# A change to a kernel

A Trainium2 kernel in Tile. Each change is traced through the code before it is run; then its result is given, and at the end why.

## The inputs

From the reference program:

~~~python
kernel_name = 'mk_seq_postln_d2_jaxref_r4_9bc4da'
~~~

The reference program's inputs, by name, type and shape:

~~~text
L0_attn_data: float32 [4, 1024, 1024]
L0_attn_weight: float32 [1024, 1024]
L0_attn_mask: int32 [1024, 1024]
L0_ffn_weight: float32 [1024, 1024]
L0_ffn_bias: float32 [1024]
L0_ffn_lora_A: float32 [3, 16, 1024]
L0_ffn_lora_B: float32 [3, 1024, 16]
L0_ffn_lora_start_indices: int32 [4]
L1_attn_Win: float32 [128, 1024]
L1_attn_bin: float32 [128]
L1_attn_ln1_w: float32 [4, 128]
L1_attn_ln1_b: float32 [4, 128]
L1_attn_phz_re: float32 [4, 128]
L1_attn_phz_im: float32 [4, 128]
L1_attn_lc_re: float32 [4, 128]
L1_attn_lc_im: float32 [4, 128]
L1_attn_sc_lin: float32 [4, 128]
L1_attn_ln2_w: float32 [4, 128]
L1_attn_ln2_b: float32 [4, 128]
L1_attn_W1: float32 [4, 512, 128]
L1_attn_b1: float32 [4, 512]
L1_attn_W2: float32 [4, 128, 512]
L1_attn_b2: float32 [4, 128]
L1_attn_lnl_w: float32 [128]
L1_attn_lnl_b: float32 [128]
L1_attn_Wout: float32 [1024, 128]
L1_attn_bout: float32 [1024]
L1_ffn_W: float32 [1024, 1024]
L1_ffn_b: float32 [1024]
L1_ffn_A: float32 [8, 16, 1024]
L1_ffn_B: float32 [8, 1024, 16]
L1_ffn_router_W: float32 [8, 1024]
L1_ffn_router_b: float32 [8]
~~~

## The kernel

This version passes the check below. Parts that the changes do not touch are left out, as marked.

~~~python
from contextlib import ExitStack
import concourse.bass as bass
import concourse.tile as tile
from concourse import mybir
from concourse._compat import with_exitstack
from concourse.bass import ds
from concourse.masks import make_identity
F32 = mybir.dt.float32
I32 = mybir.dt.int32
AF = mybir.ActivationFunctionType
ALU = mybir.AluOpType
AX = mybir.AxisListType
PSUM = bass.MemoryType.PSUM
P = 128
NB = 4
S = 1024
D = 1024
NT = NB * S // P
TB = S // P
KC = D // P
HF = 512
BLK = 32
N_LORA, R0 = 3, 16
N_EXP, R1 = 8, 16
LORA_SCALE0 = 1.0
LORA_SCALE1 = 2.0
Q_START, Q_STOP = 179, S - 1
DEPTH, DIM, DFF = 4, 128, 512
FC = DFF // P
EPS = 1e-5
U = 512
NU = NB * S // U
_NAMES = ["ln1_w", "ln1_b", "phz_re", "phz_im", "lc_re", "lc_im", "sc_lin", "ln2_w", "ln2_b", "b2"]
COL = {n: i * DEPTH for i, n in enumerate(_NAMES)}
# ... lines 35 to 38 left out
NCOL = COL["bin"] + 3
@with_exitstack
def block_kernel(
# ... lines 42 to 56 left out
    wout_d: bass.AP,
    bout_d: bass.AP,
    w3_d: bass.AP,
    bias3_d: bass.AP,
    a3_d: bass.AP,
    b3_d: bass.AP,
    rw_d: bass.AP,
    rb_d: bass.AP,
    out_d: bass.AP,
):
    nc = tc.nc
    V, A, G, T = nc.vector, nc.scalar, nc.gpsimd, nc.tensor
    NR0 = N_LORA * R0
    NR1 = N_EXP * R1
    const = ctx.enter_context(tc.tile_pool(name="const", bufs=1))
    small = ctx.enter_context(tc.tile_pool(name="small", bufs=2))
    sb = ctx.enter_context(tc.tile_pool(name="sb", bufs=1))
    def dram(name, shape):
        return tc.dram_tile(shape, F32, name=name)
    a0_s = dram("a0_s", [KC, P, KC, P])
    a1_s = dram("a1_s", [KC, P, D])
    a3_s = dram("a3_s", [KC, P, D])
    lo_s = [dram(f"lo{i}_s", [P, D]) for i in range(4)]
    win_s = dram("win_s", [P, KC, DIM])
    wout_s = dram("wout_s", [P, D])
    bias3_s = dram("bias3_s", [1, D])
# ... lines 83 to 88 stand in the diff
    ones = const.tile([P, P], F32, name="ones")
    G.memset(ones, 1.0)
    cen = const.tile([P, P], F32, name="cen")
    V.tensor_scalar(cen, ident, -1.0 / DIM, None, ALU.add)
    avg_d = const.tile([P, 32], F32, name="avg_d")
    G.memset(avg_d, 1.0 / D)
    avg_c = const.tile([P, 32], F32, name="avg_c")
    G.memset(avg_c, 1.0 / DIM)
    eps = const.tile([P, 1], F32, name="eps")
    G.memset(eps, EPS)
    par = const.tile([P, NCOL], F32, name="par")
    nc.sync.dma_start(par, par_d)
    def col(name, i=0):
        return par[:, COL[name] + i : COL[name] + i + 1]
    def cols(name, n=DEPTH):
        return par[:, COL[name] : COL[name] + n]
    rad = const.tile([P, DEPTH], F32, name="rad")
    g1i = const.tile([P, DEPTH], F32, name="g1i")
    g2i = const.tile([P, DEPTH], F32, name="g2i")
    b1c = const.tile([P, DEPTH * FC], F32, name="b1c")
    b2c = const.tile([P, DEPTH], F32, name="b2c")
    binc = const.tile([P, 1], F32, name="binc")
    bias1c = const.tile([P, KC], F32, name="bias1c")
    boutc = const.tile([P, KC], F32, name="boutc")
    csc = const.tile([P, DEPTH, P], F32, name="csc")
    sel = const.tile([NR0, NB], F32, name="sel")
    own = const.tile([P, N_EXP], F32, name="own")
    rw = const.tile([P, KC, N_EXP], F32, name="rw")
    rb = const.tile([P, N_EXP], F32, name="rb")
    def big(name, shape, tag, bufs):
        return sb.tile(shape, F32, name=name, tag=tag, bufs=bufs)
    def half_tile(name):
        return big(name, [P, U], "act", 16)
    def c4(name):
        return big(name, [P, D], "c4", 3)
    def w1_tile(c):
        return big(f"w1_{c}", [P, D], "w1", 8)
    def w3_tile(c):
        return big(f"w3_{c}", [P, D], "w3", 8)
    def z4_tile():
        return big("z4", [P, D], "z4", 2)
    def centre_rows(w, n, out=None):
        out = w if out is None else out
        rs = small.tile([P, 1], F32, name="crow", tag="crow", bufs=4)
        k = w.shape[0]
        A.activation(w, w, AF.Identity, accum_out=rs[:k])
        V.tensor_scalar(rs[:k], rs[:k], 1.0 / n, None, ALU.mult)
        V.tensor_scalar(out, w, rs[:k], None, ALU.subtract)
    def rstd_rows(pool, sums, n, avg, tag):
        seg = n // 4
        ps = pool.tile([P, S // 4], F32, name="var", tag=tag)
        for j in range(4):
            T.matmul(
                ps[ds(32 * j, 32), :seg], lhsT=avg, rhs=sums[:, ds(j * seg, seg)],
                start=True, stop=True, tile_position=(0, 32 * j),
            )
        sd = small.tile([P, S // 4], F32, name="sd", tag=tag, bufs=1)
        A.activation(sd[:, :seg], ps[:, :seg], AF.Sqrt, bias=eps)
        V.reciprocal(sd[:, :seg], sd[:, :seg])
        return sd, seg
    def spread(dst, sd, seg):
        for j in range(4):
            G.partition_broadcast(
# ... lines 152 to 161 stand in the diff
            G.memset(blocks[ds(i * BLK, BLK), ds(i * BLK, BLK)], 1.0)
        def load_xT(g):
            xs = []
            for c in range(KC):
                x = big("xT", [P, U // P, P], "xT", KC)
                nc.sync.dma_start(
                    x, xT_d[ds(g * (U // P), U // P), :, c, :].rearrange("t p n -> p t n")
                )
                xs.append(x.rearrange("p t n -> p (t n)"))
            return xs
        xT = []
        for c in range(KC):
            mk = sb.tile([P, D], I32, name="mk", tag="c4", bufs=3)
            nc.sync.dma_start(mk, mask_d[ds(c * P, P), :])
            w = w3_tile(c)
            nc.sync.dma_start(w, w0_d[ds(c * P, P), :])
            x = big("xT", [P, U // P, P], "xT", KC)
            nc.sync.dma_start(x, xT_d[ds(0, U // P), :, c, :].rearrange("t p n -> p t n"))
# ... lines 180 to 186 stand in the diff
            w3d = w.rearrange("p (n j) -> p n j", j=BLK)
            V.tensor_tensor(w3d, w3d, keep.to_broadcast([P, D // BLK, BLK]), ALU.mult)
            V.tensor_tensor(w[:, ds(c * P, P)], w[:, ds(c * P, P)], ident, ALU.add)
            centre_rows(w, D)
            nc.sync.dma_start(
                a0_s[:, :, c, :].rearrange("o p n -> p o n"),
                w.rearrange("p (o n) -> p o n", n=P),
            )
            w0.append(w)
        first = [psm.tile([P, U], F32, name="first", tag="first") for _ in range(6)]
        for c in range(KC):
            for o in range(6):
                T.matmul(
# ... lines 200 to 206 stand in the diff
            A.copy(z, ps)
            if o == 0:
                A.activation(ssum, ps, AF.Square)
            else:
                sq = big("sq", [P, U], "sq", 2)
                A.activation(sq, ps, AF.Square)
# ... lines 213 to 427 stand in the diff
            tc.add_manual_dep(
                ins.ins, last_pe[0].ins.name,
                mybir.DependencyInfo(
                    mybir.DependencyClass.NoSync, mybir.DependencyReason.DATA
                ),
                reason="dense order",
            )
        last_pe[0] = ins
    def product(lhs, rhs, n):
        ps = mmp.tile([P, U], F32, name="mm", tag="mm")
        for c in range(n):
            ins = T.matmul(ps, lhsT=lhs(c), rhs=rhs(c), start=(c == 0), stop=(c == n - 1))
            if c == 0:
                in_turn(ins)
        return ps
    def norm_rows(ssum):
        rs = big("rs", [P, U], "rs", 3)
        sd, seg = rstd_rows(stp, ssum, U, avg_d, "sd")
        spread(rs, sd, seg)
        return rs
    def stage0(g):
        if g == 0:
            ssum, z = ssum0, z1
            xs, todo = xT, (6, 7)
        else:
            xs, todo = load_xT(g), range(KC)
            ssum, z = big("ssum", [P, U], "ssum", 2), []
        for o in todo:
            if g < 2:
                w = lambda c: w0[c][:, ds(o * P, P)]
            else:
                wo = big("a0", [P, KC, P], "a0", 2)
                nc.sync.dma_start(wo, a0_s[o])
# ... lines 461 to 467 stand in the diff
        V.tensor_scalar(b[:n, :], b[:n, :], gate, None, ALU.mult)
        for c in range(KC):
            for j in range(2):
                ps = product(
                    lambda _: aT[:n, ds(c * P, P)], lambda _: b[:n, ds(j * HF, HF)], 1
                )
                V.tensor_tensor(
                    ws[c][:, ds(j * HF, HF)], ws[c][:, ds(j * HF, HF)], ps, ALU.add
                )
    def load_w(tile_of, src):
        ws = []
        for c in range(KC):
            w = tile_of(c)
            nc.sync.dma_start(w, src[c])
            ws.append(w)
        return ws
    def finish_ln(z, ssum, bias):
        rs = norm_rows(ssum)
        for c in range(KC):
            V.scalar_tensor_tensor(z[c], z[c], bias[:, c : c + 1], rs, ALU.add, ALU.mult)
    def square_in(c, z, bias, ssum):
        b = bias[:, c : c + 1]
        if c == 0:
            A.activation(ssum, z, AF.Square, bias=b)
        else:
            sq = big("sq", [P, U], "sq", 2)
            A.activation(sq, z, AF.Square, bias=b)
            V.tensor_tensor(ssum, ssum, sq, ALU.add)
    def stage1(g, z, rs, w1, h):
        ssum, z2 = big("ssum", [P, U], "ssum", 2), []
        for o in range(KC):
            ps = product(lambda c: w1[c][:, ds(o * P, P)], lambda c: z[c], KC)
            y = half_tile("z2")
            V.tensor_tensor(y, ps, rs, ALU.mult)
            square_in(o, y, bias1c, ssum)
            z2.append(y)
        finish_ln(z2, ssum, bias1c)
        win = c4("win")
        nc.sync.dma_start(win, win_s.rearrange("p c n -> p (c n)"))
        for c in range(KC):
            nc.sync.dma_start(x2_s[g][c], z2[c])
        ps = product(lambda c: win[:, ds(c * DIM, DIM)], lambda c: z2[c], KC)
        A.activation(h[:, ds((g % 2) * U, U)], ps, AF.Identity, bias=binc)
    def leave(g, h):
        wo = c4("wout")
        nc.sync.dma_start(wo, wout_s)
        ssum, z = big("ssum", [P, U], "ssum", 2), []
        for o in range(KC):
            xr = big("x2r", [P, U], "x2r", 2)
            nc.sync.dma_start(xr, x2_s[g][o])
            ps = product(
                lambda _: wo[:, ds(o * P, P)], lambda _: h[:, ds((g % 2) * U, U)], 1
            )
            y = half_tile("x3")
            V.tensor_tensor(y, ps, xr, ALU.add)
# ... lines 523 to 538 stand in the diff
        lg = stp.tile([P, N_EXP], F32, name="lg", tag="sd")
        for c in range(KC):
            qr = small.tile([P, P], F32, name="qr", tag="qr")
            V.tensor_scalar(qr, ones, q[:, c : c + 1], None, ALU.mult)
            T.matmul(lg, lhsT=qr, rhs=rw[:, c, :], start=(c == 0), stop=(c == KC - 1))
        e = small.tile([P, N_EXP], F32, name="e", tag="e")
        V.tensor_tensor(e, lg, rb, ALU.add)
        mx = small.tile([P, 1], F32, name="mx", tag="mx")
        V.tensor_reduce(mx, e, AX.X, ALU.max)
        V.tensor_scalar(e, e, mx, None, ALU.subtract)
        A.activation(e, e, AF.Exp)
        tot = small.tile([P, 1], F32, name="tot", tag="tot")
        V.tensor_reduce(tot, e, AX.X, ALU.add)
        V.reciprocal(tot, tot)
        V.tensor_tensor(e, e, own, ALU.mult)
        mine = small.tile([P, 1], F32, name="mine", tag="mine")
        V.tensor_reduce(mine, e, AX.X, ALU.add)
# ... lines 556 to 562 stand in the diff
            z = z4_tile()
            st = small.tile([P, 2], F32, name="st4", tag="st4", bufs=4)
            for j in range(2):
                js = ds(j * HF, HF)
                ps = product(
                    lambda c: xs[c][:, ds(t * P, P)], lambda c: w3[c][:, js], KC
                )
                V.tensor_tensor(z[:, js], ps, bias[:, js], ALU.add)
                sq = big("sq", [P, U], "sq", 2)
                A.activation(sq, z[:, js], AF.Square, accum_out=st[:, j : j + 1])
            r = small.tile([P, 1], F32, name="r4", tag="r4", bufs=4)
            V.tensor_scalar(st[:, 1:2], st[:, 1:2], 1.0 / D, EPS, ALU.mult, ALU.add)
            A.activation(r, st[:, 0:1], AF.Sqrt, bias=st[:, 1:2], scale=1.0 / D)
            V.reciprocal(r, r)
            V.tensor_scalar(z, z, r, None, ALU.mult)
            nc.sync.dma_start(out_d[ds(g * U + t * P, P), :], z)
    def channel_rs(h):
        sq = big("csq", [P, S], "t", 3)
        A.activation(sq, h, AF.Square)
        sd, seg = rstd_rows(stp, sq, S, avg_c, "sc")
        rs = big("crs", [P, S], "t", 3)
        spread(rs, sd, seg)
        return rs
    def sequence(h):
        for l in range(DEPTH):
            ct, sn = big("ct", [P, S], "ct", 1), big("sn", [P, S], "sn", 1)
            nc.sync.dma_start(ct, ct_s[l])
            nc.sync.dma_start(sn, sn_s[l])
            mw = big("mw", [P, 2 * DFF], "mw", 1)
            nc.sync.dma_start(mw, mw_s[l])
            y = channel_rs(h)
            V.tensor_tensor(y, h, y, ALU.mult)
            A.activation(y, y, AF.Silu, bias=col("ln1_b", l), scale=col("ln1_w", l))
            u = big("u", [P, S], "t", 3)
            decay = rad[:, l : l + 1].to_broadcast([P, S])
            V.tensor_tensor(u, ct, y, ALU.mult)
            V.tensor_tensor_scan(u, decay, u, g1i[:, l : l + 1], ALU.mult, ALU.add)
            V.tensor_tensor(y, sn, y, ALU.mult)
            V.tensor_tensor_scan(y, decay, y, g2i[:, l : l + 1], ALU.mult, ALU.add)
            V.tensor_tensor(u, ct, u, ALU.mult)
            V.tensor_tensor(y, sn, y, ALU.mult)
            V.tensor_tensor(u, u, y, ALU.add)
            for j in range(2):
                js = ds(j * HF, HF)
                cv = ap2.tile([P, HF], F32, name="cv", tag="a")
                T.matmul(cv, lhsT=csc[:, l, :], rhs=u[:, js], start=True, stop=True)
                V.tensor_tensor(h[:, js], h[:, js], cv, ALU.add)
            y = channel_rs(h)
            V.tensor_tensor(y, h, y, ALU.mult)
            for j in range(2):
                js = ds(j * HF, HF)
                o2 = accp.tile([P, HF], F32, name="o2", tag="o2")
                for f in range(FC):
                    a = ap2.tile([P, HF], F32, name="a_ps", tag="a")
                    T.matmul(a, lhsT=mw[:, ds(f * P, P)], rhs=y[:, js], start=True, stop=True)
                    s = big("a_sb", [P, HF], "a_sb", 3)
                    A.activation(s, a, AF.Silu, bias=b1c[:, l * FC + f : l * FC + f + 1])
                    T.matmul(
                        o2, lhsT=mw[:, ds(DFF + f * DIM, DIM)], rhs=s,
                        start=(f == 0), stop=(f == FC - 1),
                    )
                V.scalar_tensor_tensor(
                    h[:, js], o2, b2c[:, l : l + 1], h[:, js], ALU.add, ALU.add
# ... lines 626 to 653 stand in the diff
    def chunked(w):
        return w.reshape(w.shape[0], KC, P).transpose(2, 1, 0)
    x = g["L0_attn_data"].reshape(NB * S, D)
    p = {k[len("L1_attn_"):]: v for k, v in g.items() if k.startswith("L1_attn_")}
    par = [p[n].T for n in _NAMES]
    par.append(p["b1"].reshape(DEPTH * FC, P).T)
    par += [p[n].reshape(DIM, 1) for n in ("bin", "lnl_w", "lnl_b")]
    arrays = {
        "x": x,
        "xT": x.reshape(NT, P, KC, P).transpose(0, 3, 2, 1),
        "w0": g["L0_attn_weight"].T,
        "mask": g["L0_attn_mask"].T,
        "w1": g["L0_ffn_weight"].T,
        "bias1": g["L0_ffn_bias"].reshape(1, D),
        "a1": chunked(g["L0_ffn_lora_A"].reshape(N_LORA * R0, D)),
        "b1": g["L0_ffn_lora_B"].transpose(0, 2, 1).reshape(N_LORA * R0, D),
        "starts": g["L0_ffn_lora_start_indices"].reshape(1, 4),
        "win": chunked(p["Win"]),
        "par": np.concatenate(par, axis=1),
        "mw1": p["W1"].transpose(0, 2, 1),
        "mw2": p["W2"].reshape(DEPTH, DIM, FC, P).transpose(0, 3, 2, 1),
        "wout": p["Wout"].T,
        "bout": p["bout"].reshape(1, D),
        "w3": g["L1_ffn_W"].T,
        "bias3": g["L1_ffn_b"].reshape(1, D),
        "a3": chunked(g["L1_ffn_A"].reshape(N_EXP * R1, D)),
# ... lines 680 to 684 left out
def kernel(**inputs):
# ... lines 686 to 689 left out
    args = [
        nc.dram_tensor(n, a.shape, mybir.dt.from_np(a.dtype), kind="ExternalInput").ap()
        for n, a in arrays.items()
    ]
    args.append(nc.dram_tensor("out_0_dram", (NB * S, D), F32, kind="ExternalOutput").ap())
# ... lines 695 to 698 left out
~~~

## The check

Each version is built for the chip and then run in the instruction-level simulator with its race detector on. The run must end, and the outputs must be finite and agree with the reference within bounds. A version can fail by a data race, a semaphore race, a deadlock, NaN or inf, wrong values, a read of memory that it has not written, or a refusal by the build. The simulator fills memory that was never written with NaN and refuses most reads of bytes that still belong to an earlier tile. Tile gives a tile its slot at its first write; tiles of one tag take their slots in the order in which the code first writes them, while other ready work may be reordered; a deadlock over slots is found when the kernel is built.

## Change 1, to the kernel above

~~~diff
--- before.py
+++ after.py
@@ -83,6 +83,7 @@
     mw_s = [dram(f"mw{l}_s", [P, 2 * DFF]) for l in range(DEPTH)]
     ct_s = [dram(f"ct{l}_s", [P, S]) for l in range(DEPTH)]
     sn_s = [dram(f"sn{l}_s", [P, S]) for l in range(DEPTH)]
+    x3_s = [[dram(f"x3_{g}_{c}_s", [P, U]) for c in range(KC)] for g in range(NU)]
     x2_s = [[dram(f"x2_{g}_{c}_s", [P, U]) for c in range(KC)] for g in range(NU)]
     ident = const.tile([P, P], F32, name="ident")
     make_identity(nc, ident)
@@ -152,10 +153,8 @@
                 dst[:, ds(j * seg, seg)], sd[32 * j : 32 * j + 1, :seg], channels=P
             )
     w0 = []
-    with (
-        tc.tile_pool(name="ps_0", bufs=2, space=PSUM) as ps0,
-        tc.tile_pool(name="ps_m", bufs=6, space=PSUM) as psm,
-    ):
+    stp = ctx.enter_context(tc.tile_pool(name="ps_st", bufs=1, space=PSUM))
+    with tc.tile_pool(name="ps_m", bufs=6, space=PSUM) as psm:
         blocks = const.tile([P, P], F32, name="blocks")
         G.memset(blocks, 0.0)
         for i in range(P // BLK):
@@ -180,7 +179,7 @@
             xT.append(x.rearrange("p t n -> p (t n)"))
             rows = small.tile([P, D // BLK], F32, name="rows", tag="rows")
             V.tensor_reduce(rows, mk.rearrange("p (n j) -> p n j", j=BLK), AX.X, ALU.add)
-            sums = ps0.tile([P, D // BLK], F32, name="sums", tag="ps0")
+            sums = stp.tile([P, D // BLK], F32, name="sums", tag=("sd", "sc")[c % 2])
             T.matmul(sums, lhsT=blocks, rhs=rows, start=True, stop=True)
             keep = small.tile([P, D // BLK, 1], F32, name="keep", tag="keep")
             V.tensor_scalar(keep.rearrange("p n j -> p (n j)"), sums, 0.0, None, ALU.is_gt)
@@ -200,7 +199,6 @@
                     first[o], lhsT=w0[c][:, ds(o * P, P)], rhs=xT[c],
                     start=(c == 0), stop=(c == KC - 1),
                 )
-        prepare = lambda: None
         ssum0 = big("ssum", [P, U], "ssum", 2)
         def evict0(o, ps, ssum):
             z = half_tile("z1")
@@ -213,215 +211,34 @@
                 V.tensor_tensor(ssum, ssum, sq, ALU.add)
             return z
         z1 = [evict0(o, first[o], ssum0) for o in range(6)]
-        def prep_weight(dst, tile_of, src):
-            ws = []
-            for c in range(KC):
-                w = tile_of(c)
-                nc.sync.dma_start(w, src[ds(c * P, P), :])
-                V.tensor_tensor(w[:, ds(c * P, P)], w[:, ds(c * P, P)], ident, ALU.add)
-                centre_rows(w, D)
-                nc.sync.dma_start(dst[c], w)
-                ws.append(w)
-            return ws
-        w1 = prep_weight(a1_s, w1_tile, w1_d)
-        def prep_lora(a_d, b_d, ka, kb, n):
-            at = c4("at_raw")
-            a = at[:, : KC * n].rearrange("p (c n) -> p c n", n=n)
-            nc.sync.dma_start(a, a_d)
-            aT = c4("aT")
-            for g in range(2):
-                tp = ps0.tile([P, HF], F32, name="aTp", tag="ps0")
-                for c in range(4):
-                    T.transpose(tp[:n, ds(c * P, P)], a[:, 4 * g + c, :], ident)
-                A.copy(aT[:n, ds(g * HF, HF)], tp[:n, :])
-            nc.sync.dma_start(lo_s[ka][:n, :], aT[:n, :])
-            b = c4("b_raw")
-            nc.sync.dma_start(b[:n, :], b_d)
-            centre_rows(b[:n, :], D)
-            nc.sync.dma_start(lo_s[kb][:n, :], b[:n, :])
-        prep_lora(a1_d, b1_d, 0, 1, NR0)
-        starts = small.tile([NR0, 4], I32, name="starts", bufs=1)
-        nc.sync.dma_start(starts, start_d.partition_broadcast(NR0))
-        startf = small.tile([NR0, 4], F32, name="startf", bufs=1)
-        V.tensor_copy(startf, starts)
-        need = small.tile([NR0, 1], F32, name="need", bufs=1)
-        G.memset(need, 2.0)
-        for n in range(1, N_LORA):
-            G.affine_select(
-                out=need, in_=need, compare_op=ALU.is_ge, fill=2.0 + n,
-                base=n * R0 - 1, pattern=[[0, 1]], channel_multiplier=-1,
-            )
-        for b in range(NB):
-            le = small.tile([NR0, 4], F32, name="le")
-            V.tensor_scalar(le, startf, float(b), None, ALU.is_le)
-            cnt = small.tile([NR0, 1], F32, name="cnt")
-            V.tensor_reduce(cnt, le, AX.X, ALU.add)
-            V.tensor_scalar(
-                sel[:, b : b + 1], cnt, need, LORA_SCALE0, ALU.is_equal, ALU.mult
-            )
-        braw = small.tile([2 * KC, P], F32, name="braw", bufs=1)
-        nc.sync.dma_start(braw[:KC, :], bias1_d.rearrange("o (c p) -> (o c) p", p=P))
-        nc.sync.dma_start(braw[KC:, :], bout_d.rearrange("o (c p) -> (o c) p", p=P))
-        btp = ps0.tile([P, 2 * KC], F32, name="btp", tag="ps0")
-        T.transpose(btp, braw, ident[: 2 * KC, : 2 * KC])
-        bcol = small.tile([P, 2 * KC], F32, name="bcol", bufs=1)
-        V.tensor_copy(bcol, btp)
-        def centre_cols(dst, src):
-            tot = ps0.tile([P, KC], F32, name="tot", tag="ps0")
-            T.matmul(tot, lhsT=ones, rhs=src, start=True, stop=True)
-            m = small.tile([P, 1], F32, name="mcol")
-            V.tensor_reduce(m, tot, AX.X, ALU.add)
-            V.tensor_scalar(m, m, 1.0 / D, None, ALU.mult)
-            V.tensor_scalar(dst, src, m, None, ALU.subtract)
-        centre_cols(bias1c, bcol[:, :KC])
-        win = c4("win_raw")
-        win3 = win.rearrange("p (c n) -> p c n", n=DIM)
-        nc.sync.dma_start(win3, win_d)
-        wr = small.tile([P, KC, 1], F32, name="wr", bufs=1)
-        V.tensor_reduce(wr.rearrange("p c o -> p (c o)"), win3, AX.X, ALU.add)
-        V.tensor_scalar(wr, wr, 1.0 / DIM, None, ALU.mult)
-        V.tensor_tensor(win3, win3, wr.to_broadcast([P, KC, DIM]), ALU.subtract)
-        nc.sync.dma_start(win_s, win3)
-        for dst, src, n in ((binc, cols("bin", 1), 1), (b2c, cols("b2"), DEPTH)):
-            cp = ps0.tile([P, DEPTH], F32, name="cp", tag="ps0")
-            T.matmul(cp[:, :n], lhsT=cen, rhs=src, start=True, stop=True)
-            V.tensor_copy(dst, cp[:, :n])
-        for l in range(DEPTH):
-            V.tensor_scalar(csc[:, l, :], cen, col("sc_lin", l), None, ALU.mult)
-            mw = c4("mw_raw")
-            nc.sync.dma_start(mw[:, :DFF], mw1_d[l])
-            bp = ps0.tile([P, FC], F32, name="bp", tag="ps0")
-            for f in range(FC):
-                T.matmul(
-                    bp[:, f : f + 1], lhsT=mw[:, ds(f * P, P)], rhs=col("ln2_b", l),
-                    start=True, stop=True,
-                )
-            V.tensor_tensor(
-                b1c[:, ds(l * FC, FC)], par[:, ds(COL["b1"] + l * FC, FC)], bp, ALU.add
-            )
-            V.tensor_scalar(mw[:, :DFF], mw[:, :DFF], col("ln2_w", l), None, ALU.mult)
-            m2 = mw[:, DFF:].rearrange("p (f n) -> p f n", n=DIM)
-            nc.sync.dma_start(m2, mw2_d[l])
-            mr = small.tile([P, FC, 1], F32, name="mr")
-            V.tensor_reduce(mr.rearrange("p f o -> p (f o)"), m2, AX.X, ALU.add)
-            V.tensor_scalar(mr, mr, 1.0 / DIM, None, ALU.mult)
-            V.tensor_tensor(m2, m2, mr.to_broadcast([P, FC, DIM]), ALU.subtract)
-            nc.sync.dma_start(mw_s[l], mw)
-        wo = c4("wout_raw")
-        nc.sync.dma_start(wo, wout_d)
-        op = ps0.tile([P, KC], F32, name="op", tag="ps0")
-        for c in range(KC):
-            T.matmul(
-                op[:, c : c + 1], lhsT=wo[:, ds(c * P, P)], rhs=col("lnl_b"),
-                start=True, stop=True,
-            )
-        V.tensor_tensor(bcol[:, KC:], bcol[:, KC:], op, ALU.add)
-        centre_cols(boutc, bcol[:, KC:])
-        V.tensor_scalar(wo, wo, col("lnl_w"), None, ALU.mult)
-        centre_rows(wo, D)
-        nc.sync.dma_start(wout_s, wo)
-        NLV = 10
-        pc = small.tile([P, NLV, DEPTH], F32, name="pc", bufs=1)
-        ps = small.tile([P, NLV, DEPTH], F32, name="ps", bufs=1)
-        def new(tag, bufs=None):
-            return small.tile([P, DEPTH], F32, name=tag, tag=tag, bufs=bufs)
-        re, im = cols("phz_re"), cols("phz_im")
-        m, t0, t1 = new("m", 1), new("t0"), new("t1")
-        V.tensor_scalar(t0, re, -1.0, None, ALU.mult)
-        V.tensor_tensor(m, re, t0, ALU.max)
-        V.tensor_tensor(m, m, im, ALU.max)
-        V.tensor_scalar(t1, im, -1.0, None, ALU.mult)
-        V.tensor_tensor(m, m, t1, ALU.max)
-        ms, a, b = new("ms", 1), new("a", 1), new("b", 1)
-        V.tensor_scalar(ms, m, 1e-30, None, ALU.max)
-        V.reciprocal(ms, ms)
-        V.tensor_tensor(a, re, ms, ALU.mult)
-        V.tensor_tensor(b, im, ms, ALU.mult)
-        def sumsq(dst, u, v):
-            w = new("sq4")
-            V.tensor_tensor(dst, u, u, ALU.mult)
-            V.tensor_tensor(w, v, v, ALU.mult)
-            V.tensor_tensor(dst, dst, w, ALU.add)
-        q, z, nrm, inv = new("q4", 1), new("z", 1), new("nrm", 1), new("inv", 1)
-        sumsq(q, a, b)
-        V.tensor_scalar(z, q, 1e-20, None, ALU.is_lt)
-        V.tensor_tensor(a, a, z, ALU.add)
-        V.tensor_tensor(q, q, z, ALU.add)
-        A.activation(nrm, q, AF.Sqrt)
-        V.reciprocal(inv, nrm)
-        V.tensor_tensor(inv, inv, q, ALU.mult)
-        V.tensor_tensor(nrm, nrm, inv, ALU.add)
-        V.tensor_scalar(nrm, nrm, 0.5, None, ALU.mult)
-        V.reciprocal(inv, nrm)
-        V.tensor_tensor(pc[:, 0, :], a, inv, ALU.mult)
-        V.tensor_tensor(ps[:, 0, :], b, inv, ALU.mult)
-        V.tensor_tensor(nrm, nrm, m, ALU.mult)
-        A.activation(rad, nrm, AF.Tanh)
-        def unit(c, s):
-            f = new("f")
-            sumsq(f, c, s)
-            V.tensor_scalar(f, f, -0.5, 1.5, ALU.mult, ALU.add)
-            V.tensor_tensor(c, c, f, ALU.mult)
-            V.tensor_tensor(s, s, f, ALU.mult)
-        unit(pc[:, 0, :], ps[:, 0, :])
-        for k in range(1, NLV):
-            c0, s0, c1, s1 = pc[:, k - 1, :], ps[:, k - 1, :], pc[:, k, :], ps[:, k, :]
-            w, v = new("w"), new("v")
-            V.tensor_tensor(w, s0, s0, ALU.mult)
-            V.tensor_tensor(v, c0, c0, ALU.mult)
-            V.tensor_tensor(c1, v, w, ALU.subtract)
-            V.scalar_tensor_tensor(s1, c0, 2.0, s0, ALU.mult, ALU.mult)
-            unit(c1, s1)
-        w, v = new("w"), new("v")
-        V.tensor_tensor(w, pc[:, 0, :], cols("lc_re"), ALU.mult)
-        V.tensor_tensor(v, ps[:, 0, :], cols("lc_im"), ALU.mult)
-        V.tensor_tensor(g1i, w, v, ALU.subtract)
-        w, v = new("w"), new("v")
-        V.tensor_tensor(w, pc[:, 0, :], cols("lc_im"), ALU.mult)
-        V.tensor_tensor(v, ps[:, 0, :], cols("lc_re"), ALU.mult)
-        V.tensor_tensor(w, w, v, ALU.add)
-        V.tensor_scalar(g2i, w, -1.0, None, ALU.mult)
-        for l in range(DEPTH):
-            ct, sn = big("ct", [P, S], "ct", 1), big("sn", [P, S], "sn", 1)
-            V.memset(ct[:, 0:1], 1.0)
-            V.memset(sn[:, 0:1], 0.0)
-            for k in range(NLV):
-                n = 1 << k
-                ck, sk = pc[:, k, l : l + 1], ps[:, k, l : l + 1]
-                lo, hi = ds(0, n), ds(n, n)
-                w1t = big("w1t", [P, S], "t", 3)
-                V.tensor_scalar(w1t[:, :n], sn[:, lo], sk, None, ALU.mult)
-                V.scalar_tensor_tensor(
-                    ct[:, hi], ct[:, lo], ck, w1t[:, :n], ALU.mult, ALU.subtract
-                )
-                w2t = big("w2t", [P, S], "t", 3)
-                V.tensor_scalar(w2t[:, :n], ct[:, lo], sk, None, ALU.mult)
-                V.scalar_tensor_tensor(
-                    sn[:, hi], sn[:, lo], ck, w2t[:, :n], ALU.mult, ALU.add
-                )
-            nc.sync.dma_start(ct_s[l], ct)
-            nc.sync.dma_start(sn_s[l], sn)
-        G.memset(own, 1.0)
-        G.affine_select(
-            out=own, in_=own, compare_op=ALU.is_ge, fill=0.0,
-            base=0, pattern=[[-R1, N_EXP]], channel_multiplier=1,
-        )
-        G.affine_select(
-            out=own, in_=own, compare_op=ALU.is_ge, fill=0.0,
-            base=R1 - 1, pattern=[[R1, N_EXP]], channel_multiplier=-1,
-        )
-        nc.sync.dma_start(rw, rw_d)
-        nc.sync.dma_start(rb, rb_d.partition_broadcast(P))
-        prep_lora(a3_d, b3_d, 2, 3, NR1)
-        b3r = c4("b3r")[:1, :]
-        nc.sync.dma_start(b3r, bias3_d)
-        centre_rows(b3r, D)
-        nc.sync.dma_start(bias3_s, b3r)
-        prep_weight(a3_s, lambda c: z4_tile(), w3_d)
     mmp = ctx.enter_context(tc.tile_pool(name="ps_mm", bufs=3, space=PSUM))
-    stp = ctx.enter_context(tc.tile_pool(name="ps_st", bufs=1, space=PSUM))
     accp = ctx.enter_context(tc.tile_pool(name="ps_acc", bufs=1, space=PSUM))
     ap2 = ctx.enter_context(tc.tile_pool(name="ps_a", bufs=2, space=PSUM))
+    def prep_weight(dst, tile_of, src):
+        ws = []
+        for c in range(KC):
+            w = tile_of(c)
+            nc.sync.dma_start(w, src[ds(c * P, P), :])
+            V.tensor_tensor(w[:, ds(c * P, P)], w[:, ds(c * P, P)], ident, ALU.add)
+            centre_rows(w, D)
+            nc.sync.dma_start(dst[c], w)
+            ws.append(w)
+        return ws
+    def prep_lora(a_d, b_d, ka, kb, n):
+        at = c4("at_raw")
+        a = at[:, : KC * n].rearrange("p (c n) -> p c n", n=n)
+        nc.sync.dma_start(a, a_d)
+        aT = c4("aT")
+        for g in range(2):
+            tp = stp.tile([P, HF], F32, name="aTp", tag="sd")
+            for c in range(4):
+                T.transpose(tp[:n, ds(c * P, P)], a[:, 4 * g + c, :], ident)
+            A.copy(aT[:n, ds(g * HF, HF)], tp[:n, :])
+        nc.sync.dma_start(lo_s[ka][:n, :], aT[:n, :])
+        b = c4("b_raw")
+        nc.sync.dma_start(b[:n, :], b_d)
+        centre_rows(b[:n, :], D)
+        nc.sync.dma_start(lo_s[kb][:n, :], b[:n, :])
     last_pe = [None]
     def in_turn(ins):
         if last_pe[0] is not None:
@@ -461,7 +278,7 @@
                 w = lambda c: wo[:, c, :]
             z.append(evict0(o, product(w, lambda c: xs[c], KC), ssum))
         return z, norm_rows(ssum)
-    def merge(ws, base, ka, kb, n, gate):
+    def merge(ws, ka, kb, n, gate):
         aT, b = c4("aT"), c4("b")
         nc.sync.dma_start(aT[:n, :], lo_s[ka][:n, :])
         nc.sync.dma_start(b[:n, :], lo_s[kb][:n, :])
@@ -523,16 +340,17 @@
             square_in(o, y, boutc, ssum)
             z.append(y)
         finish_ln(z, ssum, boutc)
-        return z
-    def route(xs):
-        qs = small.tile([P, 2, KC], F32, name="qs", tag="qs")
-        for k, (lo, hi) in enumerate(((Q_START, U), (0, Q_STOP - U))):
-            for c in range(KC):
-                junk = big("sq", [P, U], "sq", 2)
-                A.activation(
-                    junk[:, lo:hi], xs[k][c][:, lo:hi], AF.Identity,
-                    accum_out=qs[:, k, c : c + 1],
-                )
+        if g % 2 == 0:
+            qs[g // 2] = small.tile([P, 2, KC], F32, name="qs", tag="qs")
+        lo, hi = ((Q_START, U), (0, Q_STOP - U))[g % 2]
+        for c in range(KC):
+            nc.sync.dma_start(x3_s[g][c], z[c])
+            junk = big("sq", [P, U], "sq", 2)
+            A.activation(
+                junk[:, lo:hi], z[c][:, lo:hi], AF.Identity,
+                accum_out=qs[g // 2][:, g % 2, c : c + 1],
+            )
+    def route(qs):
         q = small.tile([P, KC], F32, name="q", tag="q")
         V.tensor_tensor(q, qs[:, 0, :], qs[:, 1, :], ALU.add)
         V.tensor_scalar(q, q, 1.0 / (Q_STOP - Q_START), None, ALU.mult)
@@ -556,7 +374,12 @@
         g = small.tile([P, 1], F32, name="gate", tag="gate")
         V.tensor_scalar(g, mine, tot, LORA_SCALE1, ALU.mult, ALU.mult)
         return g
-    def stage3(g, xs, w3):
+    def stage3(g, w3):
+        xs = []
+        for c in range(KC):
+            x = half_tile("x3")
+            nc.sync.dma_start(x, x3_s[g][c])
+            xs.append(x)
         bias = c4("bias3")
         nc.sync.dma_start(bias, bias3_s.partition_broadcast(P))
         for t in range(U // P):
@@ -626,28 +449,237 @@
                 )
         y = channel_rs(h)
         V.tensor_tensor(h, h, y, ALU.mult)
-    hs = {}
-    def enter_pair(b, w1):
+    hs, gates, w3s = {}, {}, {}
+    qs = {}
+    def enter(g, w1):
+        z, rs = stage0(g)
+        stage1(g, z, rs, w1, hs[g // 2])
+    def first_of(b, w1):
         hs[b] = big(f"h{b}", [P, S], "h", 2)
-        merge(w1, None, 0, 1, NR0, sel[:, b : b + 1])
-        for g in (2 * b, 2 * b + 1):
-            z, rs = stage0(g)
-            stage1(g, z, rs, w1, hs[b])
-    def leave_pair(b):
-        xs = [leave(2 * b + k, hs[b]) for k in range(2)]
-        gate = route(xs)
-        w3 = load_w(w3_tile, a3_s)
-        merge(w3, None, 2, 3, NR1, gate)
-        for k in range(2):
-            stage3(2 * b + k, xs[k], w3)
-    enter_pair(0, w1)
+        merge(w1, 0, 1, NR0, sel[:, b : b + 1])
+    def gated(b, tile_of):
+        w3 = load_w(tile_of, a3_s)
+        merge(w3, 2, 3, NR1, route(qs[b]))
+        return w3
+    w1 = prep_weight(a1_s, w1_tile, w1_d)
+    prep_lora(a1_d, b1_d, 0, 1, NR0)
+    starts = small.tile([NR0, 4], I32, name="starts", bufs=1)
+    nc.sync.dma_start(starts, start_d.partition_broadcast(NR0))
+    startf = small.tile([NR0, 4], F32, name="startf", bufs=1)
+    V.tensor_copy(startf, starts)
+    need = small.tile([NR0, 1], F32, name="need", bufs=1)
+    G.memset(need, 2.0)
+    for n in range(1, N_LORA):
+        G.affine_select(
+            out=need, in_=need, compare_op=ALU.is_ge, fill=2.0 + n,
+            base=n * R0 - 1, pattern=[[0, 1]], channel_multiplier=-1,
+        )
     for b in range(NB):
-        sequence(hs[b])
-        if b > 0:
-            leave_pair(b - 1)
-        if b + 1 < NB:
-            enter_pair(b + 1, load_w(w1_tile, a1_s))
-    leave_pair(NB - 1)
+        le = small.tile([NR0, 4], F32, name="le")
+        V.tensor_scalar(le, startf, float(b), None, ALU.is_le)
+        cnt = small.tile([NR0, 1], F32, name="cnt")
+        V.tensor_reduce(cnt, le, AX.X, ALU.add)
+        V.tensor_scalar(
+            sel[:, b : b + 1], cnt, need, LORA_SCALE0, ALU.is_equal, ALU.mult
+        )
+    braw = small.tile([2 * KC, P], F32, name="braw", bufs=1)
+    nc.sync.dma_start(braw[:KC, :], bias1_d.rearrange("o (c p) -> (o c) p", p=P))
+    nc.sync.dma_start(braw[KC:, :], bout_d.rearrange("o (c p) -> (o c) p", p=P))
+    btp = stp.tile([P, 2 * KC], F32, name="btp", tag="sd")
+    T.transpose(btp, braw, ident[: 2 * KC, : 2 * KC])
+    bcol = small.tile([P, 2 * KC], F32, name="bcol", bufs=1)
+    V.tensor_copy(bcol, btp)
+    def centre_cols(dst, src):
+        tot = stp.tile([P, KC], F32, name="tot", tag="sd")
+        T.matmul(tot, lhsT=ones, rhs=src, start=True, stop=True)
+        m = small.tile([P, 1], F32, name="mcol")
+        V.tensor_reduce(m, tot, AX.X, ALU.add)
+        V.tensor_scalar(m, m, 1.0 / D, None, ALU.mult)
+        V.tensor_scalar(dst, src, m, None, ALU.subtract)
+    centre_cols(bias1c, bcol[:, :KC])
+    win = c4("win_raw")
+    win3 = win.rearrange("p (c n) -> p c n", n=DIM)
+    nc.sync.dma_start(win3, win_d)
+    wr = small.tile([P, KC, 1], F32, name="wr", bufs=1)
+    V.tensor_reduce(wr.rearrange("p c o -> p (c o)"), win3, AX.X, ALU.add)
+    V.tensor_scalar(wr, wr, 1.0 / DIM, None, ALU.mult)
+    V.tensor_tensor(win3, win3, wr.to_broadcast([P, KC, DIM]), ALU.subtract)
+    nc.sync.dma_start(win_s, win3)
+    for dst, src, n in ((binc, cols("bin", 1), 1), (b2c, cols("b2"), DEPTH)):
+        cp = stp.tile([P, DEPTH], F32, name="cp", tag="sd")
+        T.matmul(cp[:, :n], lhsT=cen, rhs=src, start=True, stop=True)
+        V.tensor_copy(dst, cp[:, :n])
+    first_of(0, w1)
+    enter(0, w1)
+    for l in range(DEPTH):
+        V.tensor_scalar(csc[:, l, :], cen, col("sc_lin", l), None, ALU.mult)
+        mw = c4("mw_raw")
+        nc.sync.dma_start(mw[:, :DFF], mw1_d[l])
+        bp = stp.tile([P, FC], F32, name="bp", tag="sd")
+        for f in range(FC):
+            T.matmul(
+                bp[:, f : f + 1], lhsT=mw[:, ds(f * P, P)], rhs=col("ln2_b", l),
+                start=True, stop=True,
+            )
+        V.tensor_tensor(
+            b1c[:, ds(l * FC, FC)], par[:, ds(COL["b1"] + l * FC, FC)], bp, ALU.add
+        )
+        V.tensor_scalar(mw[:, :DFF], mw[:, :DFF], col("ln2_w", l), None, ALU.mult)
+        m2 = mw[:, DFF:].rearrange("p (f n) -> p f n", n=DIM)
+        nc.sync.dma_start(m2, mw2_d[l])
+        mr = small.tile([P, FC, 1], F32, name="mr")
+        V.tensor_reduce(mr.rearrange("p f o -> p (f o)"), m2, AX.X, ALU.add)
+        V.tensor_scalar(mr, mr, 1.0 / DIM, None, ALU.mult)
+        V.tensor_tensor(m2, m2, mr.to_broadcast([P, FC, DIM]), ALU.subtract)
+        nc.sync.dma_start(mw_s[l], mw)
+    wo = c4("wout_raw")
+    nc.sync.dma_start(wo, wout_d)
+    op = stp.tile([P, KC], F32, name="op", tag="sd")
+    for c in range(KC):
+        T.matmul(
+            op[:, c : c + 1], lhsT=wo[:, ds(c * P, P)], rhs=col("lnl_b"),
+            start=True, stop=True,
+        )
+    V.tensor_tensor(bcol[:, KC:], bcol[:, KC:], op, ALU.add)
+    centre_cols(boutc, bcol[:, KC:])
+    V.tensor_scalar(wo, wo, col("lnl_w"), None, ALU.mult)
+    centre_rows(wo, D)
+    nc.sync.dma_start(wout_s, wo)
+    NLV = 10
+    pc = small.tile([P, NLV, DEPTH], F32, name="pc", bufs=1)
+    ps = small.tile([P, NLV, DEPTH], F32, name="ps", bufs=1)
+    def new(tag, bufs=None):
+        return small.tile([P, DEPTH], F32, name=tag, tag=tag, bufs=bufs)
+    re, im = cols("phz_re"), cols("phz_im")
+    m, t0, t1 = new("m", 1), new("t0"), new("t1")
+    V.tensor_scalar(t0, re, -1.0, None, ALU.mult)
+    V.tensor_tensor(m, re, t0, ALU.max)
+    V.tensor_tensor(m, m, im, ALU.max)
+    V.tensor_scalar(t1, im, -1.0, None, ALU.mult)
+    V.tensor_tensor(m, m, t1, ALU.max)
+    ms, a, b = new("ms", 1), new("a", 1), new("b", 1)
+    V.tensor_scalar(ms, m, 1e-30, None, ALU.max)
+    V.reciprocal(ms, ms)
+    V.tensor_tensor(a, re, ms, ALU.mult)
+    V.tensor_tensor(b, im, ms, ALU.mult)
+    def sumsq(dst, u, v):
+        w = new("sq4")
+        V.tensor_tensor(dst, u, u, ALU.mult)
+        V.tensor_tensor(w, v, v, ALU.mult)
+        V.tensor_tensor(dst, dst, w, ALU.add)
+    q, z, nrm, inv = new("q4", 1), new("z", 1), new("nrm", 1), new("inv", 1)
+    sumsq(q, a, b)
+    V.tensor_scalar(z, q, 1e-20, None, ALU.is_lt)
+    V.tensor_tensor(a, a, z, ALU.add)
+    V.tensor_tensor(q, q, z, ALU.add)
+    A.activation(nrm, q, AF.Sqrt)
+    V.reciprocal(inv, nrm)
+    V.tensor_tensor(inv, inv, q, ALU.mult)
+    V.tensor_tensor(nrm, nrm, inv, ALU.add)
+    V.tensor_scalar(nrm, nrm, 0.5, None, ALU.mult)
+    V.reciprocal(inv, nrm)
+    V.tensor_tensor(pc[:, 0, :], a, inv, ALU.mult)
+    V.tensor_tensor(ps[:, 0, :], b, inv, ALU.mult)
+    V.tensor_tensor(nrm, nrm, m, ALU.mult)
+    A.activation(rad, nrm, AF.Tanh)
+    def unit(c, s):
+        f = new("f")
+        sumsq(f, c, s)
+        V.tensor_scalar(f, f, -0.5, 1.5, ALU.mult, ALU.add)
+        V.tensor_tensor(c, c, f, ALU.mult)
+        V.tensor_tensor(s, s, f, ALU.mult)
+    unit(pc[:, 0, :], ps[:, 0, :])
+    for k in range(1, NLV):
+        c0, s0, c1, s1 = pc[:, k - 1, :], ps[:, k - 1, :], pc[:, k, :], ps[:, k, :]
+        w, v = new("w"), new("v")
+        V.tensor_tensor(w, s0, s0, ALU.mult)
+        V.tensor_tensor(v, c0, c0, ALU.mult)
+        V.tensor_tensor(c1, v, w, ALU.subtract)
+        V.scalar_tensor_tensor(s1, c0, 2.0, s0, ALU.mult, ALU.mult)
+        unit(c1, s1)
+    w, v = new("w"), new("v")
+    V.tensor_tensor(w, pc[:, 0, :], cols("lc_re"), ALU.mult)
+    V.tensor_tensor(v, ps[:, 0, :], cols("lc_im"), ALU.mult)
+    V.tensor_tensor(g1i, w, v, ALU.subtract)
+    w, v = new("w"), new("v")
+    V.tensor_tensor(w, pc[:, 0, :], cols("lc_im"), ALU.mult)
+    V.tensor_tensor(v, ps[:, 0, :], cols("lc_re"), ALU.mult)
+    V.tensor_tensor(w, w, v, ALU.add)
+    V.tensor_scalar(g2i, w, -1.0, None, ALU.mult)
+    for l in range(DEPTH):
+        ct, sn = big("ct", [P, S], "ct", 1), big("sn", [P, S], "sn", 1)
+        V.memset(ct[:, 0:1], 1.0)
+        V.memset(sn[:, 0:1], 0.0)
+        for k in range(NLV):
+            n = 1 << k
+            ck, sk = pc[:, k, l : l + 1], ps[:, k, l : l + 1]
+            lo, hi = ds(0, n), ds(n, n)
+            w1t = big("w1t", [P, S], "t", 3)
+            V.tensor_scalar(w1t[:, :n], sn[:, lo], sk, None, ALU.mult)
+            V.scalar_tensor_tensor(
+                ct[:, hi], ct[:, lo], ck, w1t[:, :n], ALU.mult, ALU.subtract
+            )
+            w2t = big("w2t", [P, S], "t", 3)
+            V.tensor_scalar(w2t[:, :n], ct[:, lo], sk, None, ALU.mult)
+            V.scalar_tensor_tensor(
+                sn[:, hi], sn[:, lo], ck, w2t[:, :n], ALU.mult, ALU.add
+            )
+        nc.sync.dma_start(ct_s[l], ct)
+        nc.sync.dma_start(sn_s[l], sn)
+    G.memset(own, 1.0)
+    G.affine_select(
+        out=own, in_=own, compare_op=ALU.is_ge, fill=0.0,
+        base=0, pattern=[[-R1, N_EXP]], channel_multiplier=1,
+    )
+    G.affine_select(
+        out=own, in_=own, compare_op=ALU.is_ge, fill=0.0,
+        base=R1 - 1, pattern=[[R1, N_EXP]], channel_multiplier=-1,
+    )
+    nc.sync.dma_start(rw, rw_d)
+    nc.sync.dma_start(rb, rb_d.partition_broadcast(P))
+    enter(1, w1)
+    sequence(hs[0])
+    prep_lora(a3_d, b3_d, 2, 3, NR1)
+    b3r = c4("b3r")[:1, :]
+    nc.sync.dma_start(b3r, bias3_d)
+    centre_rows(b3r, D)
+    nc.sync.dma_start(bias3_s, b3r)
+    prep_weight(a3_s, lambda c: z4_tile(), w3_d)
+    w1 = load_w(w1_tile, a1_s)
+    first_of(1, w1)
+    enter(2, w1)
+    enter(3, w1)
+    sequence(hs[1])
+    w1 = load_w(w1_tile, a1_s)
+    leave(0, hs[0])
+    leave(1, hs[0])
+    first_of(2, w1)
+    enter(4, w1)
+    enter(5, w1)
+    sequence(hs[2])
+    leave(2, hs[1])
+    w1 = load_w(w1_tile, a1_s)
+    w3 = gated(0, w3_tile)
+    stage3(0, w3)
+    leave(3, hs[1])
+    stage3(1, w3)
+    first_of(3, w1)
+    enter(6, w1)
+    w3 = gated(1, w3_tile)
+    enter(7, w1)
+    sequence(hs[3])
+    stage3(2, w3)
+    leave(4, hs[2])
+    stage3(3, w3)
+    leave(5, hs[2])
+    w3 = gated(2, w3_tile)
+    stage3(4, w3)
+    leave(6, hs[3])
+    leave(7, hs[3])
+    w3b = gated(3, w1_tile)
+    stage3(5, w3)
+    stage3(6, w3b)
+    stage3(7, w3b)
 def _layout(inputs):
     import numpy as np
     g = {k: np.asarray(v) for k, v in inputs.items()}
~~~

### Trace

1. The diff by hunk, in order.
   - New DRAM tiles `x3_s[g][c]`, 8 x 8 of [128, 512].
   - Pool `ps_0` goes. `ps_st` (`stp`, bufs=1) opens before `ps_m`.
   - `sums` moves to `stp`, tags `sd`/`sc` by `c % 2`.
   - `prepare` goes.
   - The preparation code leaves the `with` block. Its helpers now use `stp` tag `sd`.
   - `merge` loses `base`.
   - `leave` stores `z` to `x3_s` and sums into `qs[g // 2]`. `route` takes the sums.
   - `stage3` reloads `xs` into tag `act`.
   - The driver becomes a hand-written order over `enter`, `sequence`, `leave`, `gated` and `stage3`, with `w3b` in the `w1` slots.

2. PSUM banks. In the first phase `stp` holds two tags at one buffer, so 2 banks, and `ps_m` holds 6: 8 in total. After `ps_m` closes, `mmp` 3 + `stp` 2 + `accp` 1 + `ap2` 2 = 8. The Trainium skill (PSUM) gives 8 banks of 2 KiB per partition. The largest `stp` tile is `aTp`, [128, 512] fp32, exactly 2048 bytes. `stp` is entered first and outlives `psm`, so the nesting is proper. It fits.

3. Can the single-slot tag `sd` lock up?
   - `sums` at c=0 takes `sd`, c=1 `sc`, c=2 `sd`, c=7 `sc`. Each is read by `is_gt` before its tag's next matmul.
   - `aTp` is copied by `A.copy` in each of its two trips.
   - `btp` is copied to `bcol` before `tot` is written. `cp` is copied each trip.
   - `bp` is consumed by the add into `b1c`. `op` is consumed by the add into `bcol` before `centre_cols(boutc, ...)` writes its `tot`.
   - `lg` is read into `e` before any later `var`.
   No tile's last reader follows its successor's first write in code, so program order satisfies this tag.

4. Does sharing `sd` damage an accumulation? `lg` uses `start=(c == 0)` over eight matmuls and owns the bank until `V.tensor_tensor(e, lg, rb, ALU.add)`. `bp` and `op` use start and stop on each separate column; the skill's PSUM page says the start flag clears bits and leaves data, and none of those columns accumulates afterwards. `var` covers four quadrants at 32j, all written up to `seg`. Sound.

5. Names moved into the outer body. `ps`, `a`, `b`, `m`, `q`, `z`, `w`, `v`, `win` and `wo` are now bound after the helpers are defined. Does a helper capture one of them? `product`, `stage1`, `leave`, `merge`, `route` and `stage3` each bind their own `ps`, `z`, `q`, `b`, `wo` or `win`. The closures over `w0`, `xT`, `z1`, `ssum0` and `bias1c` see names that are never rebound. `qs = {}` is bound before the first `leave`, and `leave` only assigns an item. `merge(w1, 0, 1, NR0, ...)` and `merge(w3, 2, 3, NR1, ...)` match the five parameters. No printed line calls `prepare`.

6. Who writes the constants first?
   - Before `enter(0, w1)`: `sel` for b=0..3, `bias1c`, `win_s`, `binc`, `lo_s[0]` and `lo_s[1]` are written.
   - Before `sequence(hs[0])`: `csc`, `mw_s`, `b1c`, `b2c`, `rad`, `g1i`, `g2i`, `ct_s` and `sn_s` are written.
   - Before `leave(0)`: `wout_s` and `boutc`.
   - Before `gated(0)`: `own`, `rw`, `rb`, `lo_s[2]`, `lo_s[3]` and `a3_s`; `bias3_s` precedes `stage3(0)`.
   Every reader has an earlier writer.

7. Tag `w3`, 8 slots. `w0` occupies them and is read for g < 2. Both `enter(0)` and `enter(1)` precede the first `w3_tile` load, in `gated(0)`. Set 0 serves stage3 0 and 1, and both precede `gated(1)`. Set 1 serves 2 and 3 before `gated(2)`. Set 2 serves 4 and 5.

8. Tag `w1`, 8 slots. The prepared set serves enter 0 and 1, then a reload and `first_of(1)` serve 2 and 3. The next reload follows `enter(3)`, and the third follows `enter(5)` and serves 6 and 7. Then `w3b = gated(3, w1_tile)` comes after `enter(7)`. `w3` and `w3b` sit in different slots, so `stage3(5, w3)` after `w3b` loads is safe. Merging in place cannot spoil `a1_s`, because its store is recorded earlier and Tile orders the write after that read.

9. Tag `h`, 2 slots. `h2` is first written in `enter(4)`, after `leave(0)` and `leave(1)` have read `h0`. `h3` is first written in `enter(6)`, after `leave(3, hs[1])`. Each `sequence(hs[b])` follows both halves' entry: 0/1, 2/3, 4/5, 6/7. Does a leave precede its sequence? `leave(2)` comes after sequences 1 and 2, `leave(4)` after 2, `leave(6)` after 3. The order is right.

10. Tag `act`, 16 slots. In g=0, six `z1` plus two more, then eight `z2`, makes 16. In g=1 eight new `z1` reuse slots whose products are earlier in the code. `leave` takes 8, read by the stores and the `Identity` sums; `stage3` takes 8. Only `enter` needs two sets at once.

11. `qs`, bufs=2. Slot users are qs[0] at `leave(0)`, qs[1] at `leave(2)`, qs[2] at `leave(4)`, qs[3] at `leave(6)`. `gated(0)` reads qs[0] after `leave(2)`, with two live. `gated(1)` precedes `leave(4)`, and `gated(2)` precedes `leave(6)`. Are all 16 columns written? Even g fills [:, 0, :] over 179..512, odd g [:, 1, :] over 0..511, which is 333 + 511 = 844 = 1023 - 179. The ranges match the old `route`.

12. The DRAM round trip. `x3_s[g][c]` is stored after `finish_ln`. The readers: stage3 0 after leave 0; 1 after 1; 2 and 3 after `leave(3)`; 4 and 5 after `leave(5)`; 6 and 7 after `leave(7)`. The skill's DMA page says a shared queue does not order a DMA read after an earlier DMA write; here the store and reload go through a `tc.dram_tile`, whose dependencies Tile tracks with completion semaphores, as with `x2_s`.

13. Remaining slots and the dense order. `c4` has at most three live, in `prep_lora` (`at_raw`, `aT`, `b_raw`). `ct`/`sn` with one buffer are stored to DRAM before the next pair. `in_turn` chains products in code order, the same direction as every slot reuse above, so no cycle appears. SBUF gains no tag and no larger tile; `x3_s` adds 16 MiB of HBM.

14. Weighing. No fault was met. The riskiest new access is the reload `nc.sync.dma_start(x, x3_s[g][c])`, closed by the store in `leave` to the same tracked DRAM tile, earlier in code for all eight g. Next comes the slot sharing of `w3b` in tag `w1`, closed by `enter(7, w1)` preceding it. The forecast is that the version builds, ends and agrees with the reference.

Verdict before the run: it passes the check (chance of passing: 88 in 100).

### Result

The version passed the check. It also gave the right result on a Trainium2 chip.

## Why change 1 passed

A near version produced NaN or inf:

~~~text
NonfiniteError: win_s_73 has 131072 nan elements, 100%
~~~

From that version to this one:

~~~diff
--- before.py
+++ after.py
@@ -498,6 +498,4 @@
         V.tensor_scalar(dst, src, m, None, ALU.subtract)
     centre_cols(bias1c, bcol[:, :KC])
-    first_of(0, w1)
-    enter(0, w1)
     win = c4("win_raw")
     win3 = win.rearrange("p (c n) -> p c n", n=DIM)
@@ -512,4 +510,6 @@
         T.matmul(cp[:, :n], lhsT=cen, rhs=src, start=True, stop=True)
         V.tensor_copy(dst, cp[:, :n])
+    first_of(0, w1)
+    enter(0, w1)
     for l in range(DEPTH):
         V.tensor_scalar(csc[:, l, :], cen, col("sc_lin", l), None, ALU.mult)
~~~

The driver now interleaves preparation with the main work, so a reader can be placed before its writer. The near version shows this at the first unit. `enter(0, w1)` runs `stage1`, which loads `nc.sync.dma_start(win, win_s.rearrange("p c n -> p (c n)"))` and uses `bias=binc`. In the passing version `nc.sync.dma_start(win_s, win3)` and the `V.tensor_copy(dst, cp[:, :n])` that fills `binc` both stand above `first_of(0, w1)` and `enter(0, w1)`.

The near version differs only in having those two calls just after `centre_cols(bias1c, bcol[:, :KC])`, above that store. Its message names `win_s_73` with 131072 NaN elements, 100%. That is the whole tile: 128 x 8 x 128 = 131072. Nothing had written it when it was loaded.

The deciding rule is that Tile derives dependencies from the order of accesses in the code, so a read placed before its only writer gets no wait on it. The simulator's NaN fill, given in the check, makes this visible. `binc` would also have been read before its write there; the message does not reach it.

The later preparation (`csc`, `mw_s`, `ct_s`, `rad`) may follow `enter(0, w1)` because its first reader is `sequence(hs[0])`. In the kernel before the change, the whole preparation stood before `enter_pair(0, w1)`.

The trace in hindsight. The forecast was right. Step 6 decided it: it lists `win_s` and `binc` among what is written before `enter(0, w1)`, which is exactly the order the near version breaks. Recounts hold: 2 + 6 and 3 + 2 + 1 + 2 banks are 8; 333 + 511 = 844 = 1023 - 179; 64 tiles of 256 KiB are 16 MiB. 

Step 14 ranked the `x3_s` reload as the riskiest new access, while the near run broke at `win_s`. The pass settles the open doubts over slot cycles in steps 3, 8, 10 and 13. The separate chip run gave right values as well.

To carry over. When one-time preparation is moved out of a prologue and interleaved with the units of work, list for the first unit every scratch DRAM tile and constant it reads, and check that each one's writer stands above that call in the code.
